# Depth-3 grouping of the two-wide column groups, with a retimed layer-norm prologue and drain schedule

A Trainium2 kernel in raw Bass, reviewed for correctness before it was run.

## The reference

~~~python
import numpy as np
import jax
import jax.numpy as jnp
def _softmax(x, axis=-1):
    return jax.nn.softmax(x, axis=axis)
def _gelu(x):
    return jax.nn.gelu(x, approximate=True)
def _silu(x):
    return jax.nn.silu(x)
def _sigmoid(x):
    return jax.nn.sigmoid(x)
def _layernorm(x, axis=-1, eps=1e-05):
    m = jnp.mean(x, axis=axis, keepdims=True)
    v = jnp.var(x, axis=axis, keepdims=True)
    return (x - m) / jnp.sqrt(v + eps)
def _scatter_add(tgt, idx, src, axis=0):
    return tgt.at[idx].add(src)
def _segment_sum(src, seg, n):
    return jax.ops.segment_sum(src, seg, n)
kernel_name = 'mk_adj_preln_d1_adj_r2_4ea8b2'
def setup_inputs(seed: int=0):
    np.random.seed(seed)
    _w = jnp.asarray
    def _rec_inputs():
        import jax
        import jax.numpy as jnp
        _gk = jax.random.key(seed)
        x = -0.0002928 + 1 * jax.random.normal(jax.random.fold_in(_gk, 1), (8192, 128), jnp.float32)
        _w = (1.0 + jnp.arange(8192, dtype=jnp.float32)) ** (-0.5)
        _w = _w / _w.mean()
        _pij = jnp.clip(0.000488281 * _w[:, None] * _w[None, :], 0.0, 1.0)
        _a = jax.random.uniform(jax.random.fold_in(_gk, 2), (8192, 8192)) < _pij
        _a = jnp.logical_or(_a, jnp.eye(8192, dtype=bool))
        _af = _a.astype(jnp.float32)
        _af = _af * jax.random.uniform(jax.random.fold_in(_gk, 3), (8192, 8192), jnp.float32, 0.05, 1)
        adj = _af
        return (x, adj)
    x, adj = _rec_inputs()
    def _L0_gnn_setup():
        import jax, jax.numpy as jnp
        import numpy as np
        N, D_IN, D_OUT = (8192, 128, 128)
        key = jax.random.key(seed)
        k1, k2, k3, k4 = jax.random.split(key, 4)
        x = jax.random.normal(k1, (N, D_IN), dtype=jnp.float32)
        adj = jax.random.uniform(k2, (N, N), dtype=jnp.float32)
        W = jax.random.normal(k3, (D_IN, D_OUT), dtype=jnp.float32) / np.sqrt(D_IN)
        b = jax.random.normal(k4, (D_OUT,), dtype=jnp.float32) * 0.01
        return {'x': x, 'adj': adj, 'W': W, 'b': b}
    _L0_gnn_all = _L0_gnn_setup()
    _L0_gnn_in = {k: v for k, v in _L0_gnn_all.items() if k in ('W', 'b')}
    del _L0_gnn_all
    return {'x': x, 'adj': adj, 'L0_gnn_W': _L0_gnn_in['W'], 'L0_gnn_b': _L0_gnn_in['b']}
def reference(x, adj, L0_gnn_W, L0_gnn_b):
    import jax
    import jax.numpy as jnp
    def _L0_gnn_ref(x, adj, W, b):
        import jax, jax.numpy as jnp
        import numpy as np
        N, D_IN, D_OUT = (8192, 128, 128)
        support = jnp.matmul(x, W)
        out = jnp.matmul(adj, support) + b
        return jax.nn.relu(out)
    h = jnp.maximum(_layernorm(x, axis=-1), 0.0)
    x = x + _L0_gnn_ref(h, adj, L0_gnn_W, L0_gnn_b)
    return x
_drawn_inputs = setup_inputs
def setup_inputs(seed=0):
    import zlib
    import numpy as np
    out = dict(_drawn_inputs(seed))
    spreads = {}
    factors = {'L0_gnn_b': 8.0}
    for name, (base, spread) in spreads.items():
        noise = np.random.default_rng([zlib.crc32(name.encode()), seed]).standard_normal(out[name].shape)
        drawn = base * np.exp(spread * noise) if base else spread * noise
        out[name] = jnp.asarray(drawn.astype(out[name].dtype))
    for name, factor in factors.items():
        out[name] = (out[name] * factor).astype(out[name].dtype)
    return out
~~~

## The kernel before

This version passed the check below.

~~~python
from contextlib import ExitStack
import concourse.bass as bass
from concourse import mybir
P = 128
BANK = 512
N = 8192
TILES = N // P
COL_BLOCKS = N // BANK
PSUM_BANKS = 8
WIDTHS = [6, 2, 6, 2]
DEPTHS = [1, 2, 1, 2]
FIRST_BLOCK = [0, 6, 8, 14]
FIRST_BANK = [0, 6, 0, 6]
STEPS = [TILES // d for d in DEPTHS]
FIRST_STEP = [sum(STEPS[:g]) for g in range(len(WIDTHS))]
ALL_STEPS = sum(STEPS)
LAST = ALL_STEPS - 1
RAW_SLOTS, HIGH_SLOTS, LOW_SLOTS = 4, 3, 2
WIDEST = max(w * d for w, d in zip(WIDTHS, DEPTHS)) * BANK
OPENING = [1, 1, 2, 2]
BATCHES = [(0, 1), (1, 4)] + [(t, t + 4) for t in range(4, TILES, 4)]
X_SLOTS = 4
Z_SLOTS = 2
DRAIN_AT, DRAIN_EVERY = 3, 4
PROJECT_AFTER, RELU_AFTER, STORE_AFTER = 1, 5, 10
OUT_SLOTS = 2
EPS = 1e-5
ALU = mybir.AluOpType
ACT = mybir.ActivationFunctionType
AXIS = mybir.AxisListType
F32 = mybir.dt.float32
F32R = mybir.dt.float32r
def group_of(t):
    return max(g for g in range(len(WIDTHS)) if FIRST_STEP[g] <= t)
def x_slot(j):
    return max(j - 1, 0) % X_SLOTS
def drained_at(t, after):
    for g in range(len(WIDTHS) - 1):
        for c in range(WIDTHS[g]):
            if FIRST_STEP[g + 1] + DRAIN_AT + c * DRAIN_EVERY + after == t:
                return FIRST_BLOCK[g] + c
    return None
def bank_of(n):
    g = max(g for g in range(len(WIDTHS)) if FIRST_BLOCK[g] <= n)
    return FIRST_BANK[g] + n - FIRST_BLOCK[g]
def gnn_layer(nc, x_rows, x_blocks, adj_groups, W, b, out_blocks):
    with ExitStack() as ctx:
        def sb(name, shape, dt=F32):
            return ctx.enter_context(nc.sbuf_tensor(name, shape, dt))
        def sem(name):
            return ctx.enter_context(nc.semaphore(name))
        raw = sb("raw", [P, RAW_SLOTS, WIDEST])
        high = sb("high", [P, HIGH_SLOTS, WIDEST], F32R)
        low = sb("low", [P, LOW_SLOTS, WIDEST], F32R)
        h_high = sb("h_high", [P, TILES, P], F32R)
        h_low = sb("h_low", [P, TILES, P], F32R)
        x_sb = sb("x_sb", [P, X_SLOTS, BANK])
        z_sb = sb("z_sb", [P, Z_SLOTS, BANK])
        squares = sb("squares", [P, 4, P])
        neg_sum = sb("neg_sum", [P, TILES])
        neg_mean = sb("neg_mean", [P, TILES])
        sum_squares = sb("sum_squares", [P, TILES])
        var_eps = sb("var_eps", [P, TILES])
        minus_half = sb("minus_half", [P, TILES])
        rstd = sb("rstd", [P, TILES])
        W_sb = sb("W_sb", [P, P])
        W_high = sb("W_high", [P, P], F32R)
        W_low = sb("W_low", [P, P], F32R)
        bias = sb("bias", [P, 1])
        sum_high = sb("sum_high", [P, OUT_SLOTS, BANK], F32R)
        sum_low = sb("sum_low", [P, OUT_SLOTS, BANK], F32R)
        relu_out = sb("relu_out", [P, OUT_SLOTS, BANK])
        banks = ctx.enter_context(nc.psum_tensor("banks", [P, PSUM_BANKS, BANK], F32))
        raw_landed = [sem(f"raw_landed{s}") for s in range(RAW_SLOTS)]
        opening_landed = [sem(f"opening_landed{i}") for i in range(len(OPENING))]
        closing_landed = [sem(f"closing_landed{c}") for c in range(WIDTHS[-1])]
        x_landed = [sem(f"x_landed{s}") for s in range(X_SLOTS)]
        x_first_landed = sem("x_first_landed")
        res_landed = [sem(f"res_landed{s}") for s in range(X_SLOTS)]
        params_landed = sem("params_landed")
        constants_ready = sem("constants_ready")
        summed = sem("summed")
        mean_ready = sem("mean_ready")
        squared = sem("squared")
        var_ready = sem("var_ready")
        rstd_ready = sem("rstd_ready")
        z_ready = sem("z_ready")
        h_high_ready = sem("h_high_ready")
        h_low_ready = sem("h_low_ready")
        W_high_ready = sem("W_high_ready")
        W_low_ready = sem("W_low_ready")
        opening_high = sem("opening_high")
        opening_low = sem("opening_low")
        closing_high = sem("closing_high")
        closing_low = sem("closing_low")
        high_ready = sem("high_ready")
        low_ready = sem("low_ready")
        high_used = sem("high_used")
        products_done = sem("products_done")
        closing_products = sem("closing_products")
        sum_high_ready = sem("sum_high_ready")
        sum_low_ready = sem("sum_low_ready")
        projected = sem("projected")
        relu_ready = sem("relu_ready")
        output_ready = sem("output_ready")
        stored = [sem(f"stored{s}") for s in range(X_SLOTS)]
        block = ctx.enter_context(nc.Block())
        def columns(t):
            g = group_of(t)
            return WIDTHS[g] * DEPTHS[g] * BANK
        def landed(t):
            return 16 * len([s for s in range(1, t + 1) if s % RAW_SLOTS == t % RAW_SLOTS])
        def x_landed_count(j):
            return 16 * len([i for i in range(1, j + 1) if x_slot(i) == x_slot(j)])
        def tiles_before(j):
            return BATCHES[j][0]
        @block.sync
        def _(sp):
            def load_x(j):
                if j > X_SLOTS:
                    sp.wait_ge(z_ready, BATCHES[j - X_SLOTS][1])
                first, end = BATCHES[j]
                at = first % 4
                into = x_sb[:, x_slot(j), at * P:(at + end - first) * P]
                sp.dma_start(into, x_rows[:, first * P:end * P]) \
                  .then_inc(x_first_landed if j == 0 else x_landed[x_slot(j)], 16)
            def load_residual(n):
                if n < X_SLOTS:
                    sp.wait_ge(z_ready, TILES)
                else:
                    sp.wait_ge(stored[n % X_SLOTS], 16 * (n // X_SLOTS))
                sp.dma_start(x_sb[:, n % X_SLOTS, :], x_blocks[n]).then_inc(res_landed[n % X_SLOTS], 16)
            def store(n):
                sp.wait_ge(output_ready, n + 1)
                sp.dma_start(out_blocks[n], x_sb[:, n % X_SLOTS, :]).then_inc(stored[n % X_SLOTS], 16)
            load_x(0)
            start = 0
            for i, width in enumerate(OPENING):
                cols = slice(start * BANK, (start + width) * BANK)
                sp.dma_start(raw[:, 0, cols], adj_groups[0][0][:, cols]).then_inc(opening_landed[i], 16)
                start += width
                if i == 0:
                    load_x(1)
                if i == 1:
                    load_x(2)
            sp.dma_start(W_sb[:, :], W).then_inc(params_landed, 16)
            sp.dma_start(bias[:, :], b).then_inc(params_landed, 16)
            for t in range(1, ALL_STEPS):
                g = group_of(t)
                s = t - FIRST_STEP[g]
                if g == 0 and s % 4 == 1 and s // 4 + 3 < len(BATCHES):
                    load_x(s // 4 + 3)
                if t >= RAW_SLOTS:
                    sp.wait_ge(low_ready, t - RAW_SLOTS + 1)
                if t == LAST:
                    half = columns(t) // WIDTHS[g]
                    for c in range(WIDTHS[g]):
                        cols = slice(c * half, (c + 1) * half)
                        sp.dma_start(raw[:, t % RAW_SLOTS, cols], adj_groups[g][s][:, cols]) \
                          .then_inc(closing_landed[c], 16)
                else:
                    sp.dma_start(raw[:, t % RAW_SLOTS, 0:columns(t)], adj_groups[g][s]) \
                      .then_inc(raw_landed[t % RAW_SLOTS], 16)
                n = drained_at(t, 0)
                if n is not None:
                    load_residual(n)
                n = drained_at(t, STORE_AFTER)
                if n is not None:
                    store(n)
            for t in range(ALL_STEPS, ALL_STEPS + STORE_AFTER):
                n = drained_at(t, STORE_AFTER)
                if n is not None:
                    store(n)
            for n in range(FIRST_BLOCK[-1], COL_BLOCKS):
                load_residual(n)
            for n in range(FIRST_BLOCK[-1], COL_BLOCKS):
                store(n)
            for s in range(X_SLOTS):
                sp.wait_ge(stored[s], 16 * (COL_BLOCKS // X_SLOTS))
        @block.gpsimd
        def _(pool):
            nc.gpsimd.memset(minus_half[:, :], -0.5).then_inc(constants_ready, 1)
            pool.wait_ge(constants_ready, 1)
            for j, (first, end) in enumerate(BATCHES):
                pool.wait_ge(var_ready, j + 1)
                nc.gpsimd.tensor_tensor(rstd[:, first:end], var_eps[:, first:end],
                                        minus_half[:, first:end], ALU.pow).then_inc(rstd_ready, 1)
                pool.wait_ge(rstd_ready, j + 1)
                if j >= 3:
                    pool.wait_ge(h_low_ready, BATCHES[j - Z_SLOTS][1])
                for t in range(first, end):
                    cols = slice(t % 4 * P, t % 4 * P + P)
                    nc.gpsimd.tensor_scalar(z_sb[:, x_slot(j) % Z_SLOTS, cols],
                                            x_sb[:, x_slot(j), cols],
                                            neg_mean[:, t:t + 1], rstd[:, t:t + 1],
                                            ALU.add, ALU.mult).then_inc(z_ready, 1)
        @block.scalar
        def _(act):
            def square(j, tiles):
                act.wait_ge(mean_ready, j + 1)
                for t in tiles:
                    cols = slice(t % 4 * P, t % 4 * P + P)
                    if t >= 4:
                        act.wait_ge(squared, t - 3)
                    nc.scalar.activation(squares[:, t % 4, :], x_sb[:, x_slot(j), cols], ACT.Square,
                                         bias=neg_mean[:, t:t + 1],
                                         accum_out=sum_squares[:, t:t + 1]).then_inc(squared, 1)
            def rectify(j):
                first, end = BATCHES[j]
                act.wait_ge(z_ready, end)
                at = first % 4
                nc.scalar.activation(h_high[:, first:end, :],
                                     z_sb[:, x_slot(j) % Z_SLOTS, at * P:(at + end - first) * P]
                                     .rearrange("p (t d) -> p t d", d=P),
                                     ACT.Relu).then_inc(h_high_ready, 1)
            def opening(i):
                start = sum(OPENING[:i])
                cols = slice(start * BANK, (start + OPENING[i]) * BANK)
                act.wait_ge(opening_landed[i], 16)
                nc.scalar.activation(high[:, 0, cols], raw[:, 0, cols], ACT.Copy).then_inc(opening_high, 1)
            def sum_to_high(n):
                if n >= OUT_SLOTS:
                    act.wait_ge(projected, n - OUT_SLOTS + 1)
                nc.scalar.activation(sum_high[:, n % OUT_SLOTS, :], banks[:, bank_of(n), :],
                                     ACT.Copy).then_inc(sum_high_ready, 1)
            def relu(n):
                act.wait_ge(projected, n + 1)
                if n >= OUT_SLOTS:
                    act.wait_ge(output_ready, n - OUT_SLOTS + 1)
                nc.scalar.activation(relu_out[:, n % OUT_SLOTS, :], banks[:, bank_of(n), :], ACT.Relu,
                                     bias=bias[:, 0:1]).then_inc(relu_ready, 1)
            square(0, range(0, 1))
            opening(0)
            rectify(0)
            opening(1)
            square(1, range(1, 4))
            opening(2)
            rectify(1)
            opening(3)
            act.wait_ge(params_landed, 32)
            nc.scalar.activation(W_high[:, :], W_sb[:, :], ACT.Copy).then_inc(W_high_ready, 1)
            for t in range(1, ALL_STEPS):
                g = group_of(t)
                s = t - FIRST_STEP[g]
                if t >= HIGH_SLOTS:
                    act.wait_ge(low_ready, t - HIGH_SLOTS + 1)
                    act.wait_ge(high_used, t - HIGH_SLOTS + 1)
                if t == LAST:
                    half = columns(t) // WIDTHS[g]
                    for c in range(WIDTHS[g]):
                        cols = slice(c * half, (c + 1) * half)
                        act.wait_ge(closing_landed[c], 16)
                        nc.scalar.activation(high[:, t % HIGH_SLOTS, cols], raw[:, t % RAW_SLOTS, cols],
                                             ACT.Copy).then_inc(closing_high, 1)
                else:
                    act.wait_ge(raw_landed[t % RAW_SLOTS], landed(t))
                    nc.scalar.activation(high[:, t % HIGH_SLOTS, 0:columns(t)],
                                         raw[:, t % RAW_SLOTS, 0:columns(t)],
                                         ACT.Copy).then_inc(high_ready, 1)
                j = (t - 1) // 4 + 2
                if g == 0 and j < len(BATCHES):
                    first = BATCHES[j][0]
                    if t % 4 == 1:
                        square(j, range(first, first + 2))
                    if t % 4 == 2:
                        square(j, range(first + 2, first + 4))
                    if t % 4 == 0:
                        rectify(j)
                n = drained_at(t, 0)
                if n is not None:
                    act.wait_ge(products_done, FIRST_STEP[group_of(t)])
                    sum_to_high(n)
                n = drained_at(t, RELU_AFTER)
                if n is not None:
                    relu(n)
            for c in range(WIDTHS[-1]):
                act.wait_ge(closing_products, c + 1)
                sum_to_high(FIRST_BLOCK[-1] + c)
            for c in range(WIDTHS[-1]):
                relu(FIRST_BLOCK[-1] + c)
        @block.vector
        def _(dve):
            def mean(j):
                first, end = BATCHES[j]
                at = first % 4
                if j == 0:
                    dve.wait_ge(x_first_landed, 16)
                else:
                    dve.wait_ge(x_landed[x_slot(j)], x_landed_count(j))
                nc.vector.tensor_reduce(neg_sum[:, first:end],
                                        x_sb[:, x_slot(j), at * P:(at + end - first) * P]
                                        .rearrange("p (t d) -> p t d", d=P),
                                        AXIS.X, ALU.add, negate=True).then_inc(summed, 1)
                dve.wait_ge(summed, j + 1)
                nc.vector.tensor_scalar(neg_mean[:, first:end], neg_sum[:, first:end], 1.0 / P, None,
                                        ALU.mult).then_inc(mean_ready, 1)
            def variance(j):
                first, end = BATCHES[j]
                dve.wait_ge(squared, end)
                nc.vector.tensor_scalar(var_eps[:, first:end], sum_squares[:, first:end], 1.0 / P, EPS,
                                        ALU.mult, ALU.add).then_inc(var_ready, 1)
            def rectified_low(j):
                first, end = BATCHES[j]
                at = first % 4
                dve.wait_ge(h_high_ready, j + 1)
                nc.vector.scalar_tensor_tensor(h_low[:, first:end, :],
                                               z_sb[:, x_slot(j) % Z_SLOTS, at * P:(at + end - first) * P]
                                               .rearrange("p (t d) -> p t d", d=P),
                                               0.0, h_high[:, first:end, :].bitcast(F32),
                                               ALU.max, ALU.subtract).then_inc(h_low_ready, end - first)
            def opening(i):
                start = sum(OPENING[:i])
                cols = slice(start * BANK, (start + OPENING[i]) * BANK)
                dve.wait_ge(opening_high, i + 1)
                last = nc.vector.tensor_tensor(low[:, 0, cols], raw[:, 0, cols],
                                               high[:, 0, cols].bitcast(F32), ALU.subtract)
                last.then_inc(opening_low if i < len(OPENING) - 1 else low_ready, 1)
            def sum_to_low(n):
                dve.wait_ge(sum_high_ready, n + 1)
                nc.vector.tensor_tensor(sum_low[:, n % OUT_SLOTS, :], banks[:, bank_of(n), :],
                                        sum_high[:, n % OUT_SLOTS, :].bitcast(F32),
                                        ALU.subtract).then_inc(sum_low_ready, 1)
            def add_x(n):
                dve.wait_ge(relu_ready, n + 1)
                dve.wait_ge(res_landed[n % X_SLOTS], 16 * (n // X_SLOTS + 1))
                nc.vector.tensor_tensor(x_sb[:, n % X_SLOTS, :], x_sb[:, n % X_SLOTS, :],
                                        relu_out[:, n % OUT_SLOTS, :], ALU.add).then_inc(output_ready, 1)
            mean(0)
            variance(0)
            rectified_low(0)
            opening(0)
            mean(1)
            opening(1)
            variance(1)
            opening(2)
            rectified_low(1)
            opening(3)
            mean(2)
            dve.wait_ge(W_high_ready, 1)
            nc.vector.tensor_tensor(W_low[:, :], W_sb[:, :], W_high[:, :].bitcast(F32),
                                    ALU.subtract).then_inc(W_low_ready, 1)
            for t in range(1, ALL_STEPS):
                g = group_of(t)
                if t >= LOW_SLOTS:
                    dve.wait_ge(products_done, t - LOW_SLOTS + 1)
                if t == LAST:
                    half = columns(t) // WIDTHS[g]
                    for c in range(WIDTHS[g]):
                        cols = slice(c * half, (c + 1) * half)
                        dve.wait_ge(closing_high, c + 1)
                        nc.vector.tensor_tensor(low[:, t % LOW_SLOTS, cols], raw[:, t % RAW_SLOTS, cols],
                                                high[:, t % HIGH_SLOTS, cols].bitcast(F32),
                                                ALU.subtract).then_inc(closing_low, 1)
                else:
                    dve.wait_ge(high_ready, t)
                    nc.vector.tensor_tensor(low[:, t % LOW_SLOTS, 0:columns(t)],
                                            raw[:, t % RAW_SLOTS, 0:columns(t)],
                                            high[:, t % HIGH_SLOTS, 0:columns(t)].bitcast(F32),
                                            ALU.subtract).then_inc(low_ready, 1)
                j = (t - 1) // 4 + 2
                if g == 0 and j < len(BATCHES):
                    if t % 4 == 2:
                        variance(j)
                    if t % 4 == 0:
                        rectified_low(j)
                        if j + 1 < len(BATCHES):
                            mean(j + 1)
                n = drained_at(t, 0)
                if n is not None:
                    sum_to_low(n)
                n = drained_at(t, RELU_AFTER)
                if n is not None:
                    add_x(n)
            for c in range(WIDTHS[-1]):
                sum_to_low(FIRST_BLOCK[-1] + c)
            for c in range(WIDTHS[-1]):
                add_x(FIRST_BLOCK[-1] + c)
        @block.tensor
        def _(pe):
            def product(t, c, k, h, tile, slot, start=False, stop=False):
                g = group_of(t)
                at = (c * DEPTHS[g] + k) * BANK
                return nc.tensor.matmul(banks[:, FIRST_BANK[g] + c, :],
                                        h[:, (t - FIRST_STEP[g]) * DEPTHS[g] + k, :],
                                        tile[:, slot, at:at + BANK], start=start, stop=stop)
            def h_is_there(t, sem_of, counts_tiles):
                if group_of(t) > 0:
                    return
                j = max(j for j in range(len(BATCHES)) if BATCHES[j][0] <= t)
                if t == BATCHES[j][0]:
                    pe.wait_ge(sem_of, BATCHES[j][1] if counts_tiles else j + 1)
            def project(n):
                slot = n % OUT_SLOTS
                out = banks[:, bank_of(n), :]
                if n == 0:
                    pe.wait_ge(W_low_ready, 1)
                pe.wait_ge(sum_low_ready, n + 1)
                nc.tensor.matmul(out, W_high[:, :], sum_high[:, slot, :], start=True, stop=False)
                nc.tensor.matmul(out, W_low[:, :], sum_high[:, slot, :], start=False, stop=False)
                nc.tensor.matmul(out, W_high[:, :], sum_low[:, slot, :], start=False, stop=True) \
                  .then_inc(projected, 1)
            h_is_there(0, h_high_ready, False)
            for i in range(len(OPENING)):
                pe.wait_ge(opening_high, i + 1)
                if i == 0:
                    pe.wait_ge(h_low_ready, 1)
                for c in range(sum(OPENING[:i]), sum(OPENING[:i + 1])):
                    product(0, c, 0, h_high, high, 0, start=True)
                    last = product(0, c, 0, h_low, high, 0)
            last.then_inc(high_used, 1)
            for i in range(len(OPENING)):
                if i < len(OPENING) - 1:
                    pe.wait_ge(opening_low, i + 1)
                else:
                    pe.wait_ge(low_ready, 1)
                for c in range(sum(OPENING[:i]), sum(OPENING[:i + 1])):
                    last = product(0, c, 0, h_high, low, 0)
            last.then_inc(products_done, 1)
            for t in range(1, LAST):
                g = group_of(t)
                s = t - FIRST_STEP[g]
                order = [(c, k) for k in range(DEPTHS[g]) for c in range(WIDTHS[g])]
                opens, closes = s == 0, s == STEPS[g] - 1
                pe.wait_ge(high_ready, t)
                h_is_there(t, h_high_ready, False)
                if opens and g >= 2:
                    pe.wait_ge(relu_ready, FIRST_BLOCK[g - 1])
                for c, k in order:
                    product(t, c, k, h_high, high, t % HIGH_SLOTS, start=opens and k == 0)
                h_is_there(t, h_low_ready, True)
                for c, k in order:
                    last = product(t, c, k, h_low, high, t % HIGH_SLOTS)
                last.then_inc(high_used, 1)
                pe.wait_ge(low_ready, t + 1)
                for c, k in order:
                    last = product(t, c, k, h_high, low, t % LOW_SLOTS, stop=closes and k == DEPTHS[g] - 1)
                last.then_inc(products_done, 1)
                n = drained_at(t, PROJECT_AFTER)
                if n is not None:
                    project(n)
            t = LAST
            g = group_of(t)
            for c in range(WIDTHS[g]):
                pe.wait_ge(closing_high, c + 1)
                for k in range(DEPTHS[g]):
                    product(t, c, k, h_high, high, t % HIGH_SLOTS)
                    product(t, c, k, h_low, high, t % HIGH_SLOTS)
                pe.wait_ge(closing_low, c + 1)
                for k in range(DEPTHS[g]):
                    last = product(t, c, k, h_high, low, t % LOW_SLOTS, stop=k == DEPTHS[g] - 1)
                last.then_inc(closing_products, 1)
            for c in range(WIDTHS[g]):
                project(FIRST_BLOCK[g] + c)
def kernel(x, adj, L0_gnn_W, L0_gnn_b):
    import numpy as np
    import concourse.bacc as bacc
    from concourse.bass_utils import run_bass_kernel_spmd
    nc = bacc.Bacc("TRN2", target_bir_lowering=False, num_devices=1)
    x, adj = np.asarray(x), np.asarray(adj)
    arrays = {
        "x_rows": np.ascontiguousarray(x.reshape(TILES, P, P).transpose(1, 0, 2)).reshape(P, TILES * P),
        "x_blocks": np.ascontiguousarray(x.T.reshape(P, COL_BLOCKS, BANK).transpose(1, 0, 2)),
        "W": np.ascontiguousarray(L0_gnn_W),
        "b": np.ascontiguousarray(L0_gnn_b).reshape(P, 1),
    }
    for g, (first, width, depth) in enumerate(zip(FIRST_BLOCK, WIDTHS, DEPTHS)):
        rows = adj[first * BANK:(first + width) * BANK].reshape(width, BANK, STEPS[g], depth, P)
        arrays[f"adj{g}"] = np.ascontiguousarray(rows.transpose(2, 4, 0, 3, 1)) \
            .reshape(STEPS[g], P, width * depth * BANK)
    ap = {name: nc.dram_tensor(name, a.shape, F32, kind="ExternalInput").ap() for name, a in arrays.items()}
    out = nc.dram_tensor("out_blocks", (COL_BLOCKS, P, BANK), F32, kind="ExternalOutput").ap()
    gnn_layer(nc, ap["x_rows"], ap["x_blocks"], [ap[f"adj{g}"] for g in range(len(WIDTHS))],
              ap["W"], ap["b"], out)
    result = run_bass_kernel_spmd(nc, [arrays], core_ids=[0]).results[0]["out_blocks"]
    return np.ascontiguousarray(result.transpose(0, 2, 1)).reshape(N, P)
~~~

## The change

The narrow column groups now carry three contraction tiles per step instead of two. A narrow step then moves as many columns as a six-wide step, and the total falls from 192 steps to 172, with a one-tile remainder step closing each narrow group. Because the second group now has only 22 steps, the six drains of the first group follow an explicit list, `DRAIN_AT = [3, 6, 8, 11, 13, 16]`, with the relu one step closer to its drain. Layer-norm loads, squares, means and rectification are pulled earlier so that each batch of `h` is ready before the tensor engine needs it.

~~~diff
--- before.py
+++ after.py
@@ -7,12 +7,12 @@
 TILES = N // P
 COL_BLOCKS = N // BANK
 PSUM_BANKS = 8
 WIDTHS = [6, 2, 6, 2]
-DEPTHS = [1, 2, 1, 2]
+DEPTHS = [1, 3, 1, 3]
 FIRST_BLOCK = [0, 6, 8, 14]
 FIRST_BANK = [0, 6, 0, 6]
-STEPS = [TILES // d for d in DEPTHS]
+STEPS = [-(-TILES // d) for d in DEPTHS]
 FIRST_STEP = [sum(STEPS[:g]) for g in range(len(WIDTHS))]
 ALL_STEPS = sum(STEPS)
 LAST = ALL_STEPS - 1
 RAW_SLOTS, HIGH_SLOTS, LOW_SLOTS = 4, 3, 2
@@ -20,10 +20,10 @@
 OPENING = [1, 1, 2, 2]
 BATCHES = [(0, 1), (1, 4)] + [(t, t + 4) for t in range(4, TILES, 4)]
 X_SLOTS = 4
 Z_SLOTS = 2
-DRAIN_AT, DRAIN_EVERY = 3, 4
-PROJECT_AFTER, RELU_AFTER, STORE_AFTER = 1, 5, 10
+DRAIN_AT = [3, 6, 8, 11, 13, 16]
+PROJECT_AFTER, RELU_AFTER, STORE_AFTER = 1, 4, 10
 OUT_SLOTS = 2
 EPS = 1e-5
 ALU = mybir.AluOpType
 ACT = mybir.ActivationFunctionType
@@ -31,14 +31,17 @@
 F32 = mybir.dt.float32
 F32R = mybir.dt.float32r
 def group_of(t):
     return max(g for g in range(len(WIDTHS)) if FIRST_STEP[g] <= t)
+def depth_of(t):
+    g = group_of(t)
+    return min(DEPTHS[g], TILES - (t - FIRST_STEP[g]) * DEPTHS[g])
 def x_slot(j):
     return max(j - 1, 0) % X_SLOTS
 def drained_at(t, after):
     for g in range(len(WIDTHS) - 1):
         for c in range(WIDTHS[g]):
-            if FIRST_STEP[g + 1] + DRAIN_AT + c * DRAIN_EVERY + after == t:
+            if FIRST_STEP[g + 1] + DRAIN_AT[c] + after == t:
                 return FIRST_BLOCK[g] + c
     return None
 def bank_of(n):
     g = max(g for g in range(len(WIDTHS)) if FIRST_BLOCK[g] <= n)
@@ -106,15 +109,13 @@
         stored = [sem(f"stored{s}") for s in range(X_SLOTS)]
         block = ctx.enter_context(nc.Block())
         def columns(t):
             g = group_of(t)
-            return WIDTHS[g] * DEPTHS[g] * BANK
+            return WIDTHS[g] * depth_of(t) * BANK
         def landed(t):
             return 16 * len([s for s in range(1, t + 1) if s % RAW_SLOTS == t % RAW_SLOTS])
         def x_landed_count(j):
             return 16 * len([i for i in range(1, j + 1) if x_slot(i) == x_slot(j)])
-        def tiles_before(j):
-            return BATCHES[j][0]
         @block.sync
         def _(sp):
             def load_x(j):
                 if j > X_SLOTS:
@@ -142,15 +143,17 @@
                 if i == 0:
                     load_x(1)
                 if i == 1:
                     load_x(2)
+                if i == 2:
+                    load_x(3)
             sp.dma_start(W_sb[:, :], W).then_inc(params_landed, 16)
             sp.dma_start(bias[:, :], b).then_inc(params_landed, 16)
             for t in range(1, ALL_STEPS):
                 g = group_of(t)
                 s = t - FIRST_STEP[g]
-                if g == 0 and s % 4 == 1 and s // 4 + 3 < len(BATCHES):
-                    load_x(s // 4 + 3)
+                if g == 0 and s % 4 == 1 and s // 4 + 4 < len(BATCHES):
+                    load_x(s // 4 + 4)
                 if t >= RAW_SLOTS:
                     sp.wait_ge(low_ready, t - RAW_SLOTS + 1)
                 if t == LAST:
                     half = columns(t) // WIDTHS[g]
@@ -238,8 +241,9 @@
             rectify(1)
             opening(3)
             act.wait_ge(params_landed, 32)
             nc.scalar.activation(W_high[:, :], W_sb[:, :], ACT.Copy).then_inc(W_high_ready, 1)
+            square(2, range(4, 8))
             for t in range(1, ALL_STEPS):
                 g = group_of(t)
                 s = t - FIRST_STEP[g]
                 if t >= HIGH_SLOTS:
@@ -256,17 +260,17 @@
                     act.wait_ge(raw_landed[t % RAW_SLOTS], landed(t))
                     nc.scalar.activation(high[:, t % HIGH_SLOTS, 0:columns(t)],
                                          raw[:, t % RAW_SLOTS, 0:columns(t)],
                                          ACT.Copy).then_inc(high_ready, 1)
-                j = (t - 1) // 4 + 2
-                if g == 0 and j < len(BATCHES):
-                    first = BATCHES[j][0]
-                    if t % 4 == 1:
-                        square(j, range(first, first + 2))
+                if g == 0:
+                    j = t // 4 + 3
+                    if t % 4 == 1 and j < len(BATCHES):
+                        square(j, range(BATCHES[j][0], BATCHES[j][0] + 2))
                     if t % 4 == 2:
-                        square(j, range(first + 2, first + 4))
-                    if t % 4 == 0:
-                        rectify(j)
+                        if j < len(BATCHES):
+                            square(j, range(BATCHES[j][0] + 2, BATCHES[j][1]))
+                        if j - 1 < len(BATCHES):
+                            rectify(j - 1)
                 n = drained_at(t, 0)
                 if n is not None:
                     act.wait_ge(products_done, FIRST_STEP[group_of(t)])
                     sum_to_high(n)
@@ -331,12 +335,14 @@
             opening(0)
             mean(1)
             opening(1)
             variance(1)
+            mean(2)
             opening(2)
             rectified_low(1)
             opening(3)
-            mean(2)
+            variance(2)
+            mean(3)
             dve.wait_ge(W_high_ready, 1)
             nc.vector.tensor_tensor(W_low[:, :], W_sb[:, :], W_high[:, :].bitcast(F32),
                                     ALU.subtract).then_inc(W_low_ready, 1)
             for t in range(1, ALL_STEPS):
@@ -356,16 +362,17 @@
                     nc.vector.tensor_tensor(low[:, t % LOW_SLOTS, 0:columns(t)],
                                             raw[:, t % RAW_SLOTS, 0:columns(t)],
                                             high[:, t % HIGH_SLOTS, 0:columns(t)].bitcast(F32),
                                             ALU.subtract).then_inc(low_ready, 1)
-                j = (t - 1) // 4 + 2
-                if g == 0 and j < len(BATCHES):
+                if g == 0:
+                    j = t // 4 + 3
+                    if t % 4 == 0 and j < len(BATCHES):
+                        mean(j)
                     if t % 4 == 2:
-                        variance(j)
-                    if t % 4 == 0:
-                        rectified_low(j)
-                        if j + 1 < len(BATCHES):
-                            mean(j + 1)
+                        if j < len(BATCHES):
+                            variance(j)
+                        if j - 1 < len(BATCHES):
+                            rectified_low(j - 1)
                 n = drained_at(t, 0)
                 if n is not None:
                     sum_to_low(n)
                 n = drained_at(t, RELU_AFTER)
@@ -378,9 +385,9 @@
         @block.tensor
         def _(pe):
             def product(t, c, k, h, tile, slot, start=False, stop=False):
                 g = group_of(t)
-                at = (c * DEPTHS[g] + k) * BANK
+                at = (c * depth_of(t) + k) * BANK
                 return nc.tensor.matmul(banks[:, FIRST_BANK[g] + c, :],
                                         h[:, (t - FIRST_STEP[g]) * DEPTHS[g] + k, :],
                                         tile[:, slot, at:at + BANK], start=start, stop=stop)
             def h_is_there(t, sem_of, counts_tiles):
@@ -418,9 +425,9 @@
             last.then_inc(products_done, 1)
             for t in range(1, LAST):
                 g = group_of(t)
                 s = t - FIRST_STEP[g]
-                order = [(c, k) for k in range(DEPTHS[g]) for c in range(WIDTHS[g])]
+                order = [(c, k) for k in range(depth_of(t)) for c in range(WIDTHS[g])]
                 opens, closes = s == 0, s == STEPS[g] - 1
                 pe.wait_ge(high_ready, t)
                 h_is_there(t, h_high_ready, False)
                 if opens and g >= 2:
@@ -432,23 +439,23 @@
                     last = product(t, c, k, h_low, high, t % HIGH_SLOTS)
                 last.then_inc(high_used, 1)
                 pe.wait_ge(low_ready, t + 1)
                 for c, k in order:
-                    last = product(t, c, k, h_high, low, t % LOW_SLOTS, stop=closes and k == DEPTHS[g] - 1)
+                    last = product(t, c, k, h_high, low, t % LOW_SLOTS, stop=closes and k == depth_of(t) - 1)
                 last.then_inc(products_done, 1)
                 n = drained_at(t, PROJECT_AFTER)
                 if n is not None:
                     project(n)
             t = LAST
             g = group_of(t)
             for c in range(WIDTHS[g]):
                 pe.wait_ge(closing_high, c + 1)
-                for k in range(DEPTHS[g]):
+                for k in range(depth_of(t)):
                     product(t, c, k, h_high, high, t % HIGH_SLOTS)
                     product(t, c, k, h_low, high, t % HIGH_SLOTS)
                 pe.wait_ge(closing_low, c + 1)
-                for k in range(DEPTHS[g]):
-                    last = product(t, c, k, h_high, low, t % LOW_SLOTS, stop=k == DEPTHS[g] - 1)
+                for k in range(depth_of(t)):
+                    last = product(t, c, k, h_high, low, t % LOW_SLOTS, stop=k == depth_of(t) - 1)
                 last.then_inc(closing_products, 1)
             for c in range(WIDTHS[g]):
                 project(FIRST_BLOCK[g] + c)
 def kernel(x, adj, L0_gnn_W, L0_gnn_b):
@@ -463,13 +470,17 @@
         "W": np.ascontiguousarray(L0_gnn_W),
         "b": np.ascontiguousarray(L0_gnn_b).reshape(P, 1),
     }
     for g, (first, width, depth) in enumerate(zip(FIRST_BLOCK, WIDTHS, DEPTHS)):
-        rows = adj[first * BANK:(first + width) * BANK].reshape(width, BANK, STEPS[g], depth, P)
-        arrays[f"adj{g}"] = np.ascontiguousarray(rows.transpose(2, 4, 0, 3, 1)) \
-            .reshape(STEPS[g], P, width * depth * BANK)
+        rows = adj[first * BANK:(first + width) * BANK].reshape(width, BANK, TILES, P)
+        for part, k0, k1, deep in (("", 0, TILES // depth * depth, depth), ("_end", TILES // depth * depth, TILES, 1)):
+            if k1 > k0:
+                tiles = rows[:, :, k0:k1].reshape(width, BANK, (k1 - k0) // deep, deep, P)
+                arrays[f"adj{g}{part}"] = np.ascontiguousarray(tiles.transpose(2, 4, 0, 3, 1)) \
+                    .reshape((k1 - k0) // deep, P, width * deep * BANK)
     ap = {name: nc.dram_tensor(name, a.shape, F32, kind="ExternalInput").ap() for name, a in arrays.items()}
     out = nc.dram_tensor("out_blocks", (COL_BLOCKS, P, BANK), F32, kind="ExternalOutput").ap()
-    gnn_layer(nc, ap["x_rows"], ap["x_blocks"], [ap[f"adj{g}"] for g in range(len(WIDTHS))],
-              ap["W"], ap["b"], out)
+    adj_groups = [[ap[f"adj{g}{part}"][s] for part in ("", "_end") if f"adj{g}{part}" in arrays
+                   for s in range(arrays[f"adj{g}{part}"].shape[0])] for g in range(len(WIDTHS))]
+    gnn_layer(nc, ap["x_rows"], ap["x_blocks"], adj_groups, ap["W"], ap["b"], out)
     result = run_bass_kernel_spmd(nc, [arrays], core_ids=[0]).results[0]["out_blocks"]
     return np.ascontiguousarray(result.transpose(0, 2, 1)).reshape(N, P)
~~~

## The check

The check is the build for the chip, then a run in the instruction-level simulator with its race detector on. The run must end, and the outputs must be finite and agree with the reference within bounds. The ways it can end:

A. it passes
B. a data race: two accesses to the same memory (SBUF, PSUM or DRAM) that nothing orders, a PSUM bank conflict among them
C. a semaphore race: a wait that different increments can meet, or an increment or clear that is not ordered with a wait and can change what the wait sees
D. deadlock or hang: instructions wait on each other for ever, whether the build finds the cycle, the simulator stops, or the run times out
E. NaN or inf turns up in an output or on the way
F. wrong values: finite, but they differ from the reference by more than the check allows
G. a read of memory that was never written or still holds another tile's data, or an access out of bounds
H. the build refuses the kernel: no space, an operand or instruction that the hardware rules do not allow, or a check of the builder such as low-precision accumulation
I. the chip stops the program with an error

## The review, before the run

**Shapes and layout.** `STEPS` is [64, 22, 64, 22], `FIRST_STEP` is [0, 64, 86, 150] and `LAST` is 171. `depth_of` gives 3, then 1 at s = 21 (64 − 63). `adj1` and `adj3` hold 21 steps of 3072 columns, and the `_end` arrays hold one step of 1024. The host order (step, P, width, deep, BANK) matches `at = (c * depth_of(t) + k) * BANK`. `WIDEST` remains 3072, so SBUF use is unchanged at about 201 KiB per partition. Safe.

**Layer-norm pipeline.**
- `load_x(4)` at t = 1 first uses slot 3. From t = 5, `load_x(m + 4)` waits for `z_ready` of batch m, which held that slot. Safe.
- `mean` runs in order 0, 1, 2, 3 in the prologue, then mean(4) at t = 4, so the `summed` and `mean_ready` counts hold.
- `square(3)` spans t = 1 and 2, and `variance(3)` is at t = 2. `rectify(2)` and `rectified_low(2)` are also at t = 2, before tile 4 is needed. The last batch, 16, is rectified at t = 58, before tile 60.
- `z_sb` reuse is guarded by `h_low_ready >= BATCHES[j - Z_SLOTS][1]`. No cycle was found here.

**Raw, high and low rings.** Slot reuse is still guarded by `low_ready`, `high_used` and `products_done`, one increment per step. Safe.

**PSUM.** Banks 0–5 drain while banks 6 and 7 accumulate. The first sum waits on `products_done >= 64`. `project` waits on `sum_low_ready`, `relu` on `projected`, and group 2 opens after `relu_ready >= 6`. Safe.

**Output slots on the SP queue: the place that deserves the least trust.** `x_sb` has four slots shared by residual loads and stores. For n ≥ 4, `load_residual(n)` executes `sp.wait_ge(stored[n % X_SLOTS], 16 * (n // X_SLOTS))`. That count comes only from `store(n - 4)`, issued by the same SP queue. In each step SP first runs `load_residual` for `drained_at(t, 0)`, and only then `store` for `drained_at(t, STORE_AFTER)`. The store of block n − 4 must therefore fall in a strictly earlier step than the load of block n.

Step numbers for group 0 (drains at 64 + `DRAIN_AT`):
- Residual loads of blocks 0–5: t = 67, 70, 72, 75, 77, 80.
- Stores (+10): t = 77, 80, 82, 85, 87, 90.

At t = 77 both conditions hold. `drained_at(77, 0)` is 4 (64 + 13) and `drained_at(77, 10)` is 0 (64 + 3 + 10). SP issues the raw load for step 77, enters `load_residual(4)` and waits for `stored[0] >= 16`. The only increment that can reach it is `store(0)`, the next thing in SP's own program. `stored[0]` is still 0 and nothing else touches it, so SP never moves.

No raw load after step 77 is issued. ACT then starves on `raw_landed` for step 78, and DVE, PE and the rest stall behind it.

The old spacing put blocks four apart 4 × 4 = 16 steps apart, more than `STORE_AFTER` = 10. The new list has 13 − 3 = 10 and 16 − 6 = 10, exactly equal, and the tie goes the wrong way. The same tie returns at t = 80 (blocks 5 and 1), t = 163 (12 and 8) and t = 166 (13 and 9).

No engine besides SP issues a store, and the trailing store loop comes later in the same program. Nothing rescues the wait.

**Earlier failures.** Up to step 77 no unordered access, ambiguous semaphore wait, unwritten read or illegal operand was found. The data-race, PSUM and semaphore patterns match the version that passed. Numerics are the same split into high and low parts; only the tile grouping per step changes.

Chances: A 2%, B 2%, C 1%, D 92%, E 0.5%, F 1%, G 0.5%, H 1%, I 0%.

Forecast: D.

## The result

The version deadlocked.

~~~text
DeadlockException: Deadlock detected!
simulate(): machine quiescent with 42 timeline(s) still parked — deadlock:
  core 0 I-1156: parked on SemWait { wait: SyncWait { sync_type: semaphore, id: 102, ant_name: Some("raw_landed2"), wait_mode: sem_ge_imm, wait_value: Some(320), wait_reg: None }, receive_overhead_ns: 8 }
  core 0 I-1159: parked on DeviceAcquire { device: Engine { engine: Activation, component: WAIT_STAGE }, role: OTHER, parts: DeviceParts { mask: 65535, mode: 0 } }
  core 0 I-2002: parked on SemWait { wait: SyncWait { sync_type: semaphore, id: 135, ant_name: Some("high_ready"), wait_mode: sem_ge_imm, wait_value: Some(78), wait_reg: None }, receive_overhead_ns: 7 }
  core 0 I-2004: parked on DeviceAcquire { device: Engine { engine: DVE, component: WAIT_STAGE }, role: OTHER, parts: DeviceParts { mask: 65535, mode: 0 } }
  core 0 I-247: parked on SemWait { wait: SyncWait { sync_type: semaphore, id: 145, ant_name: Some("stored0"), wait_mode: sem_ge_imm, wait_value: Some(16), wait_reg: None }, receive_overhead_ns: 0 }
  core 0 I-3965: parked on DeviceAcquire { device: Engine { engine: PE, component: WAIT_STAGE }, role: OTHER, parts: DeviceParts { mask: 65535, mode: 0 } }
  core 0 I-3965: parked on SemWait { wait: SyncWait { sync_type: semaphore, id: 135, ant_name: Some("high_ready"), wait_mode: sem_ge_imm, wait_value: Some(78), wait_reg: None }, receive_overhead_ns: 29 }
  core 0 I-3966: parked on DeviceAcquire { device: Engine { engine: PE, component: WAIT_STAGE }, role: OTHER, parts: DeviceParts { mask: 65535, mode: 0 } }
  core 0 I-3967: parked on DeviceAcquire { device: Engine { engine: PE, component: WAIT_STAGE }, role: OTHER, parts: DeviceParts { mask: 65535, mode: 0 } }
  core 0 I-3968: parked on DeviceAcquire { device: Engine { engine: PE, component: WAIT_STAGE }, role: OTHER, parts: DeviceParts { mask: 65535, mode: 0 } }
  core 0 I-3969: parked on DeviceAcquire { device: Engine { engine: PE, component: WAIT_STAGE }, role: OTHER, parts: DeviceParts { mask: 65535, mode: 0 } }
  core 0 I-3970: parked on DeviceAcquire { device: Engine { engine: PE, component: WAIT_STAGE }, role: OTHER, parts: DeviceParts { mask: 65535, mode: 0 } }
  core 0 I-3971: parked on DeviceAcquire { device: Engine { engine: PE, component: WAIT_STAGE }, role: OTHER, parts: DeviceParts { mask: 65535, mode: 0 } }
  core 0 I-3972: parked on DeviceAcquire { device: Engine { engine: PE, component: WAIT_STAGE }, role: OTHER, parts: DeviceParts { mask: 65535, mode: 0 } }
  core 0 I-3976: parked on DeviceAcquir
~~~

## The repair

A later version passed the same check. Against the failing version:

~~~diff
--- before.py
+++ after.py
@@ -22,7 +22,7 @@
 X_SLOTS = 4
 Z_SLOTS = 2
 DRAIN_AT = [3, 6, 8, 11, 13, 16]
-PROJECT_AFTER, RELU_AFTER, STORE_AFTER = 1, 4, 10
+PROJECT_AFTER, RELU_AFTER, STORE_AFTER = 1, 4, 9
 OUT_SLOTS = 2
 EPS = 1e-5
 ALU = mybir.AluOpType
~~~

## Why

**The fault.** One queue waits for an event that only a later instruction of the same queue can start. Three pieces of code combine to cause it.

- `load_residual(n)`, for n of 4 and more, runs `sp.wait_ge(stored[n % X_SLOTS], 16 * (n // X_SLOTS))`.
- The only increments of `stored` come from `store(n)`, which SP itself issues.
- In each step SP runs `load_residual` for `drained_at(t, 0)` first and `store` for `drained_at(t, STORE_AFTER)` second.

So `store(n - 4)` must fall in an earlier step than `load_residual(n)`, because a tie in the same step is too late.

The change made `DRAIN_AT = [3, 6, 8, 11, 13, 16]` and kept `STORE_AFTER` at 10. `FIRST_STEP[1]` is 64.

- The residual load of block 4 falls at 64 + 13 = 77.
- The store of block 0 falls at 64 + 3 + 10 = 77.

The earlier version spaced drains 4 steps apart. Blocks four apart in the same group were then 16 steps apart, and the store came 6 steps before the load that needed it.

**Order of events.** In step 77 SP issues the raw load and then enters `load_residual(4)`, which waits for `stored[0] >= 16`. `store(0)` stands after that wait in SP's own program. `stored[0]` stays at 0, so SP stops there. Its data is not the obstacle: `add_x(0)` runs in step 67 + 4 = 71.

**The tool's message.**

- It shows a wait on `stored0` for 16. Only `load_residual(4)` asks for that value, because `load_residual(8)` and `load_residual(12)` ask for 32 and 48 and the final loop asks for 64.
- It shows a wait on `raw_landed2` for 320. That is 20 increments of 16, and the steps with t % 4 == 2 are 2, 6, …, 78, so the 20th is step 78. ACT is waiting for the first raw load that SP never issued.
- It shows two waits on `high_ready` for 78. DVE waits with `dve.wait_ge(high_ready, t)` and PE with `pe.wait_ge(high_ready, t)` at t = 78. Both wait for ACT, and ACT waits for SP.
- The `DeviceAcquire` entries, for Activation, DVE and PE, name the `WAIT_STAGE` of those engines. They are consistent with instructions queued behind the parked ones.

**The repair.** The only changed value is `STORE_AFTER`, from 10 to 9.

- Stores of blocks 0 and 1 move to steps 76 and 79, and the loads that need them stay at 77 and 80.
- In group 2, whose drains are counted from step 150, stores of blocks 8 and 9 move to 162 and 165. The loads of blocks 12 and 13 stay at 163 and 166.
- Blocks 6 and 7 load at 89 and 92. They need the stores of blocks 2 and 3, now at 81 and 84.
- Stores of blocks 12 and 13 fall at 172 and 175. The trailing loop over `range(ALL_STEPS, ALL_STEPS + STORE_AFTER)` covers 172 to 180.

This cures the fault. Every wait on `stored` now follows the store that meets it, and no wait was removed. The margin at each of the four former ties is a single step. The other two constants on that line did not change, and every other line of the change is in the version that passed.

Issuing `store` before `load_residual` within a step would also break the tie (not run).

**What is not settled.** The printed message is cut off. The run stopped at the first tie, so the ties at steps 80, 163 and 166 of the failing version are arithmetic, not observation.

## On a chip

It would hang on a chip too: the wait stands before its only producer in the SP engine's own instruction stream, so no timing of the other engines can satisfy it. This rests on the code and on the Trainium skill's "Debugging Trainium Hangs", which lists an unsatisfiable set of semaphore waits among the usual causes of a kernel hang; no chip run is shown.

## The review in hindsight

The review was right, and it predicted the symptom as well as the letter. The deciding step was to list residual loads and stores by absolute step and find that "`drained_at(77, 0)` is 4 (64 + 13) and `drained_at(77, 10)` is 0 (64 + 3 + 10)". It then read the order of the two calls inside SP's step, which turns an equality into a self-wait.

It compared the old spacing with the new: 4 × 4 = 16 against 13 − 3 = 10. That shows why an unchanged `STORE_AFTER` stopped being safe.

It also closed the escape routes by noting that no other engine issues a store and that the trailing store loop comes later in the same program. The prediction that ACT starves on `raw_landed` for step 78 matches the wait value of 320 on `raw_landed2`. No real flaw in the argument shows up against the run.

## What to carry to other kernels

When a schedule is retimed, list for each reused slot the step that frees it and the step that waits for it, using the new numbers. If one queue issues both the wait and the operation that satisfies it, the freeing operation must come strictly earlier in that queue's program, so an equal step number has to be settled by the order of the lines within the step. Recheck the distances that were left unchanged, here `STORE_AFTER`, against every new gap between users of the same slot.
